# A change to a kernel

A Trainium2 kernel in raw Bass. Each change is traced through the code before it is run; then its result is given, and at the end why.

## The inputs

The reference program's inputs, by name, type and shape:

~~~text
L0_attn_x: float32 [4, 1024, 256]
L0_attn_wq: float32 [256, 256]
L0_attn_bq: float32 [256]
L0_attn_wk: float32 [256, 256]
L0_attn_bk: float32 [256]
L0_attn_wv: float32 [256, 256]
L0_attn_bv: float32 [256]
L0_attn_wo: float32 [256, 256]
L0_attn_bo: float32 [256]
L0_ffn_sg_w: float32 [512, 256]
L0_ffn_su_w: float32 [512, 256]
L0_ffn_sd_w: float32 [256, 512]
L0_ffn_router_w: float32 [8, 256]
L0_ffn_routing_bias: float32 [8]
L0_ffn_wg: float32 [8, 512, 256]
L0_ffn_wu: float32 [8, 512, 256]
L0_ffn_wd: float32 [8, 256, 512]
L1_attn_Wq: float32 [256, 256]
L1_attn_bq: float32 [256]
L1_attn_Wk: float32 [256, 64]
L1_attn_bk: float32 [64]
L1_attn_Wv: float32 [256, 64]
L1_attn_bv: float32 [64]
L1_attn_Wo: float32 [256, 256]
L1_attn_bo: float32 [256]
L1_ffn_gate_w: float32 [8, 256]
L1_ffn_W1: float32 [8, 384, 256]
L1_ffn_W2: float32 [8, 256, 192]
L1_ffn_Ws1: float32 [768, 256]
L1_ffn_Ws2: float32 [256, 384]
~~~

## The kernel

This version passes the check below. Parts that the changes do not touch are left out, as marked.

~~~python
import concourse.bass as bass
from concourse import mybir
from contextlib import ExitStack, contextmanager
F32 = mybir.dt.float32
F32R = mybir.dt.float32r
BF16 = mybir.dt.bfloat16
I32 = mybir.dt.int32
ALU = mybir.AluOpType
ACT = mybir.ActivationFunctionType
AX = mybir.AxisListType
P = 128
B, N, D = 4, 1024, 256
T = B * N // P
TB = N // P
KD = D // P
EPS = 1e-5
HEADS, DH = 16, 16
HPB = P // DH
NKV, GROUPS = 4, 4
F16 = mybir.dt.float16
QK_SCALE = 8.0
MAX_SCALE = 1024.0
def ge(eng, sem, value):
    if not (isinstance(value, int) and value <= 0):
        eng.wait_ge(sem, value)
# ... lines 26 to 32 left out
class Core:
    def __init__(self, nc, ctx):
# ... lines 35 to 40 left out
        self.ident = ctx.enter_context(nc.sbuf_tensor("ident", [P, P], F32))
        Phase.psum = ctx.enter_context(nc.psum_tensor("psum", [P, 8 * 512], F32))
class Phase:
# ... lines 44 to 49 left out
    def sb(self, name, shape, dt=F32):
        return self.ctx.enter_context(self.nc.sbuf_tensor(f"{self.name}_{name}", shape, dt))
    def ps(self, banks=1):
        first, self.next_bank = self.next_bank, self.next_bank + banks
        return self.psum[:, first * 512:(first + banks) * 512]
    def sem(self, name):
        sem = self.nc.alloc_semaphore(f"{self.name}_{name}")
        self.taken_semaphores.append(sem)
        return sem
# ... lines 59 to 61 left out
        ended, cls.taken_semaphores = cls.taken_semaphores, []
# ... lines 63 to 103 left out
class Stats:
    def __init__(self, ph, name):
        self.nc = ph.nc
        self.halves = ph.sb(f"{name}_halves", [P, T, 6])
# ... lines 108 to 112 left out
    def aggregate(self, dve, at, n, times, mean, factor):
        nc = self.nc
        halves = self.halves[:, bass.ds(at, n), :]
# ... lines 116 to 180 left out
        self.scale = scale / self.ONE
# ... lines 182 to 185 left out
        self.rows = ph.sb("bias_rows", [2, copies, width], F16)
# ... lines 187 to 215 left out
def projected_residual(core, name, wo_dram, bias_row, o_dram=None):
    nc = core.nc
    PAIRS = T // 2
    LEAD = 2
# ... lines 220 to 223 left out
    with Phase(nc, name) as ph:
# ... lines 225 to 241 left out
        turned, high, low, projected, kept = (ph.sem(n) for n in ("turned", "high", "low", "projected", "kept"))
# ... lines 243 to 249 left out
        with ph.block() as block:
# ... lines 251 to 279 left out
            def _(pe):
                def open_heads(p):
                    pe.wait_ge(loaded[p // 2 % 2], (p // 4 + 1) * 16 * NKV)
                    ge(pe, normalised, p - 1)
                    for t in range(2):
                        for kv in range(NKV):
                            at, qt = t * 512 + kv * P, 2 * (p % 2) + t
# ... lines 287 to 329 left out
            def _(act):
# ... lines 331 to 335 left out
                def keep(p):
                    act.wait_ge(projected, p + 1)
                    nc.scalar.activation(pair(core.y, p), halves_of(out_ps[p % BANKS]), ACT.Copy, scale=1.0 / OUT_SCALE)\
                        .then_inc(kept, 1)
                def scale(p):
                    act.wait_ge(shifted, next(n for n, (a, b) in enumerate(GROUPS_OF) if p < b) + 1)
                    for i in (2 * p, 2 * p + 1):
                        nc.scalar.activation(core.y[:, i, :], core.y[:, i, :], ACT.Identity,
                                             bias=shift_y[:, i:i + 1], scale=rstd_y[:, i:i + 1]).then_inc(scaled, 1)
# ... lines 345 to 357 left out
            def _(dve):
                def normalise(p):
                    dve.wait_ge(opened, p + 1)
                    heads = open_ps[p % 2][:, :].rearrange("p (h c) -> p h c", c=32)
                    nc.vector.reciprocal(recip[p % 2][:, :], heads[:, :, DH]).then_inc(recip_done, 1)
# ... lines 363 to 379 left out
                def variance(halves, mean2, at, factor):
                    first, second = halves[:, at, 0:3], halves[:, at, 3:6]
                    nc.vector.tensor_tensor(spread[:, at], first[:, :, 1], second[:, :, 1], ALU.subtract)
                    nc.vector.tensor_tensor(mean2[:, at], first[:, :, 1], second[:, :, 1], ALU.add)
                    nc.vector.tensor_tensor(var[:, at], first[:, :, 2], second[:, :, 2], ALU.add).then_inc(summed, 1)
# ... lines 385 to 433 left out
def linear_attention(core, qkv_high, qkv_low, bias_q_col, bias_kv_row, zero_drams):
    nc = core.nc
    G = 4
    GROUPS_B = TB // G
    with Phase(nc, "la") as ph:
# ... lines 439 to 448 left out
        kv = ph.sb("kv", [P, KD, P + HPB])
# ... lines 450 to 462 left out
        s = {n: ph.sem(n) for n in ("bias_in", "ones_set", "zeroed", "masks", "xhat_done", "turned",
# ... lines 464 to 481 left out
        with ph.block() as block:
# ... lines 483 to 493 left out
            def _(pool):
# ... lines 495 to 498 left out
                done = 2
                for m, pattern in ((head_mask, [[DH, HPB], [0, DH]]), (zcol_mask, [[DH, HPB]])):
                    view = m[:, :].rearrange("p (h c) -> p h c", c=DH) if m is head_mask else m[:, :]
                    neg = [[-st, n] for st, n in pattern]
                    pool.wait_ge(s["masks"], done)
                    nc.gpsimd.affine_select(out=view, in_=view, compare_op=ALU.is_ge, fill=0.0, base=0,
                                            pattern=neg, channel_multiplier=1).then_inc(s["masks"], 1)
                    pool.wait_ge(s["masks"], done + 1)
# ... lines 507 to 518 left out
            def _(dve):
# ... lines 520 to 543 left out
                def map_k(i, j):
                    dve.wait_ge(s["expd"], i + 1)
# ... lines 546 to 601 left out
            def _(act):
                act.wait_ge(s["bias_in"], 32)
                def high(i, w):
                    act.wait_ge(s["turned"], i + 1)
# ... lines 606 to 613 left out
                def parts_k(i, j):
                    act.wait_ge(s["linear"], i + 1)
                    ge(act, s["k_done"], i - 1)
                    nc.scalar.activation(k_exp[j][:, :, :], kv_lin[j][:, 0:KD, 0:P], ACT.Exp).then_inc(s["expd"], 1)
# ... lines 618 to 640 left out
            def _(pe):
                def turn(i, j):
# ... lines 643 to 647 left out
                    last.then_inc(s["turned"], 1)
# ... lines 649 to 678 left out
                def score(b, w):
                    i = b * TB + w
                    pe.wait_ge(s["kv_done"], b * KD + KD)
                    pe.wait_ge(s["q_done"], b * (GROUPS_B * KD) + (w // G + 1) * KD)
                    ge(pe, s["y_done"], i)
                    h, u = w // G, w % G
                    for k in range(KD):
                        last = nc.tensor.matmul(num[:, k, :], qT[h][:, k, u * P:(u + 1) * P], kv[:, k, :],
                                                start=True, stop=True)
                    last.then_inc(s["numer"], 1)
# ... lines 689 to 705 left out
class Norm:
    def __init__(self, ph, name, rstd):
        self.nc, self.rstd = ph.nc, rstd
        self.halves = ph.sb(f"{name}_halves", [P, T, 6])
# ... lines 710 to 712 left out
    def count(self, i, source):
        self.nc.vector.bn_stats(self.halves[:, i, :], source[:, i, :]).then_inc(self.counted, 1)
    def sums(self, dve, n, first, last):
        nc, at = self.nc, slice(first, last)
        halves = self.halves
# ... lines 718 to 720 left out
        nc.vector.tensor_tensor(self.var[:, at], halves[:, at, 2], halves[:, at, 5], ALU.add).then_inc(self.summed, 1)
# ... lines 722 to 731 left out
        nc, at = self.nc, slice(first, last)
# ... lines 733 to 738 left out
class AttentionInputs:
    def __init__(self, ph, q_dram, k_dram):
        self.q_dram, self.k_dram = q_dram, k_dram
        self.q_stack = [ph.sb(f"q_stack{h}", [P, HEADS, N // 2], F16) for h in range(2)]
        self.k_max = ph.sb("k_max", [P, NKV, N], F16)
        self.q_in = [[ph.nc.alloc_semaphore(f"q_in{h}{kv}") for kv in range(NKV)] for h in range(2)]
        self.kmax_in = [ph.nc.alloc_semaphore(f"kmax_in{kv}") for kv in range(NKV)]
    SIDES = (0, 64)
    def load_q(self, sp, b, h, kv):
        heads = slice(kv * GROUPS, (kv + 1) * GROUPS)
        for side in self.SIDES:
            for r, part in enumerate((0, 0, 1)):
                sp.dma_start(self.q_stack[h][side + r * DH:side + (r + 1) * DH, heads, :],
                             self.q_dram[part, kv * GROUPS * DH:(kv + 1) * GROUPS * DH,
                                         bass.ds(b * N + h * (N // 2), N // 2)]
                             .rearrange("(h d) t -> d h t", d=DH)).then_inc(self.q_in[h][kv], 16)
    def load_k(self, sp, dst, sems, b, kv):
        for side in self.SIDES:
            for r, part in enumerate((0, 1, 0)):
                sp.dma_start(dst[side + r * DH:side + (r + 1) * DH, kv, :],
                             self.k_dram[part, kv * DH:(kv + 1) * DH, bass.ds(b * N, N)]).then_inc(sems[kv], 16)
    def load_first(self, sp):
        for kv in range(NKV):
            self.load_k(sp, self.k_max, self.kmax_in, 0, kv)
            self.load_q(sp, 0, 0, kv)
class QKV:
    WIDTHS = (P, P, NKV * DH)
    def __init__(self, w_dram, bias_qk, bias_v, inputs, v_all):
        self.w_dram, self.bias_qk_row, self.bias_v_row = w_dram, bias_qk, bias_v
        self.inputs, self.q_dram, self.k_dram, self.v_all = inputs, inputs.q_dram, inputs.k_dram, v_all
def gathered_residual(core, name, y_rows, qkv=None, out_dram=None):
    nc = core.nc
    PAIRS = T // 2
    G = 4
# ... lines 773 to 775 left out
    GP = G * P
    VD = NKV * DH
    by_choice = y_rows[0:2 * B * N, :].rearrange("(c t p) d -> p c t d", c=2, p=P)
    with Phase(nc, name) as ph:
# ... lines 780 to 784 left out
        if qkv is not None:
# ... lines 786 to 798 left out
            (xhat_done, turned, high, low, projected, v_projected, high_kept, low_kept, v_kept, v_cleared,
             v_bias_in) = (ph.sem(n) for n in ("xhat_done", "turned", "high", "low", "projected", "v_projected",
# ... lines 801 to 814 left out
        with ph.block() as block:
            @block.sync
            def _(sp):
# ... lines 818 to 822 left out
                def store(g):
                    sp.wait_ge(low_kept, 3 * g + 3)
                    cols = slice(g * GP, (g + 1) * GP)
# ... lines 826 to 831 left out
                def store_out(g):
                    sp.wait_ge(x_ready, 2 * g + 2)
                    first = g * G % TB
# ... lines 835 to 860 left out
            def _(pool):
                if qkv is not None:
                    nc.gpsimd.memset(qkv.v_all[:, :, :, DH:32], 0.0).then_inc(v_cleared, 1)
                    bias.gpsimd_ones()
                    pool.wait_ge(v_cleared, 1)
                    nc.gpsimd.memset(qkv.v_all[:, :, :, DH:DH + 1], 1.0).then_inc(v_cleared, 1)
# ... lines 867 to 875 left out
            def _(pe):
                if qkv is None:
                    return
                def turn(p):
# ... lines 880 to 886 left out
                    last.then_inc(turned, 1)
                def project(g):
                    pe.wait_ge(low, 2 * g + 2)
                    j = g % 2
                    for m, width in enumerate(QKV.WIDTHS):
                        ge(pe, low_kept, 3 * (g - 2) + m + 1 if m < 2 else 3 * (g - 1) + m + 1)
                        cols, out = slice(m * P, m * P + width), projected_ps(g, m)
# ... lines 894 to 919 left out
            def _(act):
                def scale(g):
# ... lines 922 to 935 left out
                def raise_high(p):
                    g = p // 2
                    act.wait_ge(turned, p + 1)
# ... lines 939 to 943 left out
                def keep_high(g, m):
                    act.wait_ge(projected, 3 * g + m + 1)
                    ge(act, stored[g % 2], g // 2 * 96)
                    nc.scalar.activation(part_high[g % 2][m][0:QKV.WIDTHS[m], :], projected_ps(g, m), ACT.Copy,
                                         scale=QK_SCALE / W_SCALE).then_inc(high_kept, 1)
# ... lines 949 to 951 left out
                for g in range(NG + DRAIN):
# ... lines 953 to 955 left out
                    if 1 <= g <= NG:
                        scale(g - 1)
# ... lines 958 to 966 left out
            def _(dve):
# ... lines 968 to 979 left out
                def lower(p):
# ... lines 981 to 983 left out
                    at = slice(p % 2 * 2 * P, (p % 2 + 1) * 2 * P)
# ... lines 985 to 989 left out
                def keep_low(g, m):
                    dve.wait_ge(high_kept, 3 * g + m + 1)
                    ge(dve, stored[g % 2], g // 2 * 96)
                    rows = slice(0, QKV.WIDTHS[m])
                    nc.vector.scalar_tensor_tensor(out=part_low[g % 2][m][rows, :], in0=projected_ps(g, m),
                                                   scalar=QK_SCALE / W_SCALE, in1=part_high[g % 2][m][rows, :],
                                                   op0=ALU.mult, op1=ALU.subtract).then_inc(low_kept, 1)
                def keep_v(g):
# ... lines 998 to 1001 left out
                    nc.vector.scalar_tensor_tensor(
                        out=qkv.v_all[:, g * G:(g + 1) * G, :, 0:DH],
                        in0=v_ps[:, 0:G * VD].rearrange("p (t h d) -> p t h d", t=G, d=DH), scalar=1.0 / W_SCALE,
                        in1=bias_v[:, :].rearrange("p (h d) -> p h d", d=DH).unsqueeze(1)
                        .to_broadcast([P, G, NKV, DH]), op0=ALU.mult, op1=ALU.add).then_inc(v_kept, 1)
                for g in range(NG + DRAIN):
                    if g == 1 and qkv is not None:
                        weights.vector_low(dve)
                        bias.vector_rows(dve, core.ident)
# ... lines 1011 to 1014 left out
                            add_second(p)
                    if 1 <= g <= NG:
                        for p in pairs_of(g - 1):
                            add(p)
                    if g < NG:
                        dve.wait_ge(added, 2 * g + 2)
                        for i in tiles_of(g):
                            y_norm.count(i, core.y)
                    if qkv is not None and 2 <= g < NG + 2:
                        for p in pairs_of(g - 2):
                            lower(p)
                    if qkv is not None and 1 <= g <= NG:
                        dve.wait_ge(x_ready, 2 * g)
                        for i in tiles_of(g - 1):
                            x_norm.count(i, core.x)
                    if qkv is not None and g >= 3:
                        for m in range(3):
                            keep_low(g - 3, m)
                        keep_v(g - 3)
                    if qkv is not None and 1 <= g <= NG:
                        x_norm.sums(dve, g - 1, (g - 1) * G, g * G)
                    if g < NG:
                        y_norm.sums(dve, g, g * G, (g + 1) * G)
def softmax_attention(core, inputs, v_all, o_dram):
    nc = core.nc
    QU = N // 2
    QT = QU // P
    QUH = QU // 2
# ... lines 1043 to 1339 stand in the diff
WORD = 8
W_SCALE = 64.0
H_SCALE = 16.0
def split_scaled(core, name, parts):
    nc = core.nc
    with Phase(nc, name) as ph:
        stage = ph.sb("stage", [P, 2, 2048])
        loaded = [ph.sem("loaded0"), ph.sem("loaded1")]
        high_done, low_done = ph.sem("high_done"), ph.sem("low_done")
        def staged(i):
            src = parts[i][0]
            flat = stage[0:src.shape[0], i % 2, 0:src.shape[1] * (src.shape[2] if len(src.shape) == 3 else 1)]
            return flat.rearrange("p (k f) -> p k f", k=src.shape[1]) if len(src.shape) == 3 else flat
        with ph.block() as block:
            @block.sync
            def _(sp):
                for i, (src, _, _) in enumerate(parts):
                    ge(sp, low_done, i - 1)
                    sp.dma_start(staged(i), src).then_inc(loaded[i % 2], 16)
            @block.scalar
            def _(act):
                for i, (_, high, _) in enumerate(parts):
                    act.wait_ge(loaded[i % 2], 16 * (i // 2 + 1))
                    nc.scalar.activation(high, staged(i), ACT.Copy, scale=W_SCALE).then_inc(high_done, 1)
            @block.vector
            def _(dve):
                for i, (_, high, low) in enumerate(parts):
# ... lines 1367 to 1369 left out
class Weights:
    PARTS = 4
    PART = 1024
    def __init__(self, ph, n, F):
        self.n, self.F, self.KF = n, F, -(-F // P)
        self.ROWS = F // self.KF
        self.UP, self.DOWN = KD * 2 * F, self.KF * D
        self.all = ph.sb("all", [P, n, 2 * (self.UP + self.DOWN)], F16)
    def up(self, half, e, k, first, last):
        at = half * self.UP + k * 2 * self.F
        return self.all[:, e, at + first:at + last]
    def down(self, half, e, k):
        at = 2 * self.UP + half * self.DOWN + k * D
        return self.all[0:self.ROWS, e, at:at + D]
    def part_shape(self, u):
        return (P, 2 * self.F) if u < 2 else (self.ROWS, self.KF // 2 * D)
    def part_source(self, up_dram, down_dram, e, u):
        if u < 2:
            return up_dram[e, u * P:(u + 1) * P, :].unsqueeze(1)
        rows = self.KF // 2 * self.ROWS
        return down_dram[e, (u - 2) * rows:(u - 1) * rows, :].rearrange("(k p) d -> p k d", p=self.ROWS)
    def part(self, half, e, u):
        rows, cols = self.part_shape(u)
        at = half * self.UP + u * 2 * self.F if u < 2 else 2 * self.UP + half * self.DOWN + (u - 2) * cols
        return self.all[0:rows, bass.ds(e, 1), at:at + cols].rearrange("p e f -> p (e f)")
    def parts(self, up_dram, down_dram):
        out = []
        for e in range(self.n):
            up = [self.all[:, e, half * self.UP:(half + 1) * self.UP].rearrange("p (k f) -> p k f", k=KD)
                  for half in range(2)]
            down = [self.all[0:self.ROWS, e, 2 * self.UP + half * self.DOWN:2 * self.UP + (half + 1) * self.DOWN]
                    .rearrange("p (k d) -> p k d", k=self.KF) for half in range(2)]
            out.append((up_dram[e, :, :].rearrange("(k p) f -> p k f", p=P), up[0], up[1]))
            out.append((down_dram[e, :, :].rearrange("(k p) d -> p k d", p=self.ROWS), down[0], down[1]))
        return out
def shared_expert(core, name, w, x_rows, r, w_next, next_dram, filled):
    nc = core.nc
    F, KF = w.F, w.KF
# ... lines 1408 to 1412 left out
    with Phase(nc, name) as ph:
        x_in = [ph.sb(f"x_in{j}", [P, 2, ROW]) for j in range(UNROLL)]
        xt = [[ph.sb(f"xt_{x}{j}", [P, KD, P], F16) for x in ("high", "low")] for j in range(2)]
        gate = [ph.sb(f"gate{j}", [P, KF * P]) for j in range(2)]
        hidden = [ph.sb(f"hidden{j}", [P, KF * P]) for j in range(2)]
        ht = [[ph.sb(f"ht_{x}{j}", [P, KF * P], F16) for x in ("high", "low")] for j in range(2)]
# ... lines 1419 to 1428 left out
        def staged_part(u):
            rows, cols = w_next.part_shape(u)
            return stage[0:rows, u % 2, 0:cols]
# ... lines 1432 to 1445 left out
        with ph.block() as block:
# ... lines 1447 to 1455 left out
            def _(pool):
                if filled is not None:
                    for zeros_out, count in filled:
                        pool.wait_ge(zeros_out, count)
# ... lines 1460 to 1474 left out
            def _(act):
                def high(i, j):
                    act.wait_ge(s["x_turned"], i + 1)
                    ge(act, s["lined"], i - 1)
                    nc.scalar.activation(xt[j][0][:, :, :], xt_ps[j][:, 0:D].rearrange("p (k t) -> p k t", k=KD),
                                         ACT.Copy).then_inc(s["xt_high"], 1)
                def again(i, w, k):
# ... lines 1482 to 1484 left out
                    nc.scalar.activation(x_in[j][:, 1, 0:D], x_in[j][:, 0, 0:D], ACT.Copy).then_inc(s["x_again"], 1)
# ... lines 1486 to 1490 left out
                def hidden_high(i, j):
                    act.wait_ge(s["hidden_done"], i + 1)
                    ge(act, s["downed"], i - 1)
                    nc.scalar.activation(ht[j][0][:, :], hidden[j][:, :], ACT.Copy).then_inc(s["h_high"], 1)
# ... lines 1495 to 1612 left out
def routed_experts(core, name, w, x_rows, y_rows, expert_of):
    nc = core.nc
    F, KF, ROWS = w.F, w.KF, w.ROWS
    n = SLOT_TILES - 1
    ended = Phase.ended_semaphores()
    WIDE = 2 * F <= 512
    ROWS_HELD = 8
    with Phase(nc, name) as ph:
# ... lines 1621 to 1637 left out
        with ph.block() as block:
# ... lines 1639 to 1645 left out
            def _(pool):
                nc.clear_and_free_semaphores(ended)
# ... lines 1648 to 1681 left out
            def _(dve):
# ... lines 1683 to 1694 left out
                def hidden_low(i, j):
                    dve.wait_ge(s["ht_high"], i + 1)
                    ge(dve, s["downed"], i - 1)
                    nc.vector.tensor_tensor(ht[j][1][0:ROWS, :, :], blocks(ht_ps[0:ROWS, 0:KF * P]),
                                            ht[j][0][0:ROWS, :, :], ALU.subtract).then_inc(s["ht_low"], 1)
# ... lines 1700 to 1721 left out
            def _(pe):
# ... lines 1723 to 1749 left out
                def line_up(i, j, e):
# ... lines 1751 to 1753 left out
                    cols = 2 * F if WIDE else F
                    three(lin_ps[j][:, 0:cols], lambda a, k: xt[j][a][:, k, :],
                          lambda b, k: w.up(b, e, k, 0, cols), KD).then_inc(s["lined"], 1)
# ... lines 1757 to 1795 left out
def route(core, name, r, normalise, bias_row):
    nc = core.nc
    with Phase(nc, name) as ph:
# ... lines 1799 to 1805 left out
        both = ph.sb("both", [P, T, E])
        before = ph.sb("before", [P, P])
# ... lines 1808 to 1822 left out
        expd = ph.sb("expd", [P, T, E])
# ... lines 1824 to 1828 left out
        with ph.block() as block:
# ... lines 1830 to 1834 left out
            def _(pool):
                nc.gpsimd.memset(ones[:, :], 1.0).then_inc(masks, 1)
                nc.gpsimd.memset(before[:, :], 1.0).then_inc(masks, 1)
# ... lines 1838 to 1841 left out
                nc.gpsimd.iota(r.row_of, pattern=[[P, T], [B * N, 2]], base=0, channel_multiplier=1).then_inc(masks, 1)
# ... lines 1843 to 1853 left out
            def _(act):
                act.wait_ge(exp_ready, 1)
                nc.scalar.activation(expd[:, :, :], shifted[:, :, :], ACT.Exp).then_inc(exp_done, 1)
# ... lines 1857 to 1934 left out
def router_logits(core, name, router, logits):
    nc = core.nc
    G = 2
    NG = T // G
    with Phase(nc, name) as ph:
# ... lines 1940 to 1943 left out
        s = {n: ph.sem(n) for n in ("xhat_done", "turned", "high", "low", "logged", "kept")}
        with ph.block() as block:
            @block.tensor
            def _(pe):
                def turn(g, j):
# ... lines 1949 to 1955 left out
                    last.then_inc(s["turned"], 1)
# ... lines 1957 to 1980 left out
            def _(act):
                def high(g, j):
                    act.wait_ge(s["turned"], g + 1)
                    ge(act, s["logged"], g - 1)
                    nc.scalar.activation(xt[j][0][:, :, :], turn_ps[j][:, :].rearrange("p (k t) -> p k t", t=P),
                                         ACT.Copy).then_inc(s["high"], 1)
# ... lines 1987 to 2036 left out
def build(nc, a, out):
    ctx = ExitStack()
    with ctx:
        Phase.taken_semaphores = []
        core = Core(nc, ctx)
# ... lines 2042 to 2056 left out
        q_dram = nc.dram_tensor("q_scratch", (2, D, B * N), F16, kind="Internal").ap()
        k_dram = nc.dram_tensor("k_scratch", (2, NKV * DH, B * N), F16, kind="Internal").ap()
        o_dram = nc.dram_tensor("o_scratch", (2 * B, NKV, P, N // 2), F32, kind="Internal").ap()
        with mixture(core, nc, "m0", 512, 512, True, a["router0"], a["bias_r0"], a["up0s"], a["down0s"], a["up0"],
                     a["down0"], x_rows[0], y_rows, filled) as r, Phase(nc, "v") as ph:
            v_all = ph.sb("v_all", [P, T, NKV, 32])
            inputs = AttentionInputs(ph, q_dram, k_dram)
# ... lines 2064 to 2108 left out
~~~

## The check

Each version is built for the chip and then run in the instruction-level simulator with its race detector on. The run must end, and the outputs must be finite and agree with the reference within bounds. A version can fail by a data race, a semaphore race, a deadlock, NaN or inf, wrong values, a read of memory that it has not written, or a refusal by the build. The simulator fills memory that was never written with NaN and refuses most reads of bytes that still belong to an earlier tile. The race detector takes semaphore waits and drains, with what follows from them, as order. Queue order serves between TensorE's matmuls and transposes, except in the row-tile case below; on another engine it does not order a compute instruction's write after an earlier compute instruction's read, whatever the distance. It also counts as data races, when nothing orders them, two engines on one PSUM bank and 32-partition quadrant, reads included; two matmuls from different row tiles of one tiling mode into one bank and quadrant; and two Pool instructions in which different Q7 cores both read or both write the same 16 partitions, the cores being counted from each operand's start partition. A wait on an engine's compute instruction covers its earlier compute instructions. Most reads of SBUF or PSUM bytes last written under another tensor's name are refused, padding included.

## Change 1, to the kernel above

~~~diff
--- before.py
+++ after.py
@@ -1043,297 +1043,228 @@
     KT = N // P
     ROWS = 3 * DH
     SIDES = (0, 64)
-    STEPS = NKV * KT
-    MAXES = HEADS * QT
-    KV_MAXES = GROUPS * QT
-    AHEAD = 4
-    BLOCK_STEPS = STEPS // 2
-    EACH = MAXES // STEPS
-    HALF = HEADS // 2
-    BATCH_EXPS = 2 * 4 * STEPS
-    WEIGHED = NKV * (KT - 1)
+    UNITS = 2 * B
+    BLOCKS = UNITS * NKV
+    BLOCK_MAXES = GROUPS * QT
+    BLOCK_EXPS = GROUPS * KT
+    EACH = BLOCK_MAXES // KT
+    LEAD = 2 * BLOCK_MAXES
+    MAX_AT = 20
+    BATCH_EXPS = 2 * NKV * BLOCK_EXPS
+    WEIGHED = KT - 1
+    MAX_IN = 16 * len(SIDES) * QT
     ended = Phase.ended_semaphores()
+    def place(n):
+        return n // (2 * NKV), n // NKV % 2, n % NKV
     with Phase(nc, "sa") as ph:
         q_stack, k_max = inputs.q_stack, inputs.k_max
         k_main = ph.sb("k_main", [P, NKV, N], F16)
         v_now = ph.sb("v_now", [P, KT, NKV, 32])
         probs = [ph.sb(f"probs{j}", [P, QU]) for j in range(16)]
-        row_max = [ph.sb(f"row_max{h}", [P, QT, HEADS]) for h in range(2)]
-        max_row = ph.sb("max_row", [HALF, QU], F16)
+        row_max = [ph.sb(f"row_max{j}", [P, QT, 32]) for j in range(2)]
+        max_half = [ph.sb(f"max_half{j}", [P, P], F16) for j in range(2)]
         o_sb = [ph.sb(f"o_sb{j}", [P, QU]) for j in range(2)]
         st_ps = [ph.ps() for j in range(3)]
         mx_ps = [ph.ps(2) for j in range(2)]
         o_ps = ph.ps()
         q_in, kmax_in = inputs.q_in, inputs.kmax_in
         kmain_in = [ph.sem(f"kmain_in{kv}") for kv in range(NKV)]
-        max_in = [[ph.sem(f"max_in{h}{half}") for half in range(2)] for h in range(2)]
-        s = {n: ph.sem(n) for n in ("pads", "v_in", "max_scored",
-                                    "maxed", "turned", "max_kept", "scored",
-                                    "expd", "weighted0", "weighted1", "o_kept", "o_out0", "o_out1")}
-        def unit_before(b, h):
-            return (b, 0) if h == 1 else (b - 1, 1)
-        def unit_after(b, h):
-            return (b, 1) if h == 0 else (b + 1, 0)
-        def block_beside(step):
-            half = (step + AHEAD) // BLOCK_STEPS + 1
-            return half >= 2, half % 2 * (MAXES // 2) + (step + AHEAD) % BLOCK_STEPS * EACH
-        EARLY = block_beside(0)[1]
-        def bank_of(h, n):
-            at = (h * (4 * STEPS) + n) % BATCH_EXPS
+        max_in = [ph.sem(f"max_in{j}") for j in range(2)]
+        o_out = [ph.sem(f"o_out{j}") for j in range(2)]
+        s = {n: ph.sem(n) for n in ("cleared", "pads", "v_in", "max_scored", "maxed", "turned", "max_rounded",
+                                    "scored", "expd", "weighted0", "weighted1", "o_kept")}
+        def bank_of(n):
+            at = n % BATCH_EXPS
             return 1 if at == BATCH_EXPS - 1 else at % 3
-        def bank_free(h, n):
-            return -1 if (h * (4 * STEPS) + n) % BATCH_EXPS in (1, BATCH_EXPS - 1) else -2
+        def bank_free(n):
+            return n - 1 if n % BATCH_EXPS in (1, BATCH_EXPS - 1) else n - 2
         with ph.block() as block:
             @block.gpsimd
             def _(pool):
-                nc.clear_and_free_semaphores(ended)
+                for j in range(2):
+                    nc.gpsimd.memset(row_max[j][:, :, :], 0.0).then_inc(s["cleared"], 1)
+                pool.wait_ge(s["cleared"], 2)
                 for side in SIDES:
                     nc.gpsimd.memset(k_main[side + 32:side + 64, :, :], -MAX_SCALE).then_inc(s["pads"], 1)
+                nc.clear_and_free_semaphores(ended)
+                pool.wait_ge(s["pads"], 2)
                 def load_v(b, kv):
-                    nc.gpsimd.tensor_copy(v_now[:, :, kv, :], v_all[:, bass.ds(b * KT, KT), kv, :]).then_inc(s["v_in"], 1)
-                def store_o(b, h, kv):
-                    done = b * (2 * NKV) + h * NKV + kv
-                    pool.wait_ge(s["o_kept"], done + 1)
-                    pool.dma_start(o_dram[b, h, kv, :, :], o_sb[kv % 2][:, :]).then_inc(s[f"o_out{kv % 2}"], 16)
-                def batch(b, last):
-                    for h in range(2):
-                        for kv in range(NKV):
-                            store_o(b, h, kv)
-                            if h == 1 and not last:
-                                load_v(b + 1, kv)
-                pool.wait_ge(s["pads"], 2)
+                    nc.gpsimd.tensor_copy(v_now[:, :, kv, :], v_all[:, b * KT:(b + 1) * KT, kv, :])\
+                        .then_inc(s["v_in"], 1)
+                def round_maxima(n):
+                    ge(pool, max_in[n % 2], MAX_IN * (n // 2))
+                    nc.gpsimd.tensor_scalar(max_half[n % 2][:, :], o_sb[n % 2][:, 0:P], 1.0 / MAX_SCALE, 1.0,
+                                            ALU.mult, ALU.mult).then_inc(s["max_rounded"], 1)
+                def store_o(n):
+                    b, h, kv = place(n)
+                    pool.dma_start(o_dram[b, h, kv, :, :], o_sb[n % 2][:, :]).then_inc(o_out[n % 2], 16)
                 for kv in range(NKV):
                     load_v(0, kv)
-                with pool.Fori(0, B - 1) as b:
-                    batch(b, False)
-                batch(B - 1, True)
+                for n in range(BLOCKS + 2):
+                    pool.wait_ge(s["o_kept"], n + 1)
+                    if n < BLOCKS:
+                        round_maxima(n)
+                    if n >= 2:
+                        store_o(n - 2)
+                        b, h, kv = place(n - 2)
+                        if h == 1 and b + 1 < B:
+                            load_v(b + 1, kv)
                 for j in range(2):
-                    pool.wait_ge(s[f"o_out{j}"], 16 * NKV * B)
+                    pool.wait_ge(o_out[j], 16 * (BLOCKS // 2))
             @block.sync
             def _(sp):
-                def put_maxima(b, h, half):
-                    heads = slice(half * HALF, (half + 1) * HALF)
-                    sp.wait_ge(s["max_kept"], b * 4 + (h * 2 + half + 1))
+                def put_maxima(n):
+                    b, h, kv = place(n)
+                    sp.wait_ge(s["max_rounded"], n + 1)
                     for side in SIDES:
-                        sp.dma_start(q_stack[h][side + ROWS:side + ROWS + 1, heads, :], max_row[:, :])\
-                            .then_inc(max_in[h][half], 16)
-                def after_main(b, h, kv):
-                    sp.wait_ge(s["scored"], b * (2 * 4 * STEPS) + h * (4 * STEPS) + (kv + 1) * (4 * KT))
-                def after_maxima(b, kv):
-                    sp.wait_ge(s["maxed"], b * (2 * MAXES) + MAXES + (kv + 1) * KV_MAXES)
-                def batch(b, last):
-                    def queries(h, kv):
-                        if not last:
-                            after_main(b, h, kv)
-                            inputs.load_q(sp, b + 1, h, kv)
-                    def keys(kv):
-                        if not last:
+                        for qt in range(QT):
+                            sp.dma_start(q_stack[h][side + ROWS:side + ROWS + 1, kv * GROUPS:(kv + 1) * GROUPS,
+                                                    qt * P:(qt + 1) * P],
+                                         max_half[n % 2][32 * qt + MAX_AT:32 * qt + MAX_AT + GROUPS, :])\
+                                .then_inc(max_in[n % 2], 16)
+                def after_scores(n):
+                    b, h, kv = place(n)
+                    if b + 1 < B:
+                        sp.wait_ge(s["scored"], (n + 1) * BLOCK_EXPS)
+                        inputs.load_q(sp, b + 1, h, kv)
+                        if h == 1:
                             inputs.load_k(sp, k_main, kmain_in, b + 1, kv)
-                    def max_keys(kv):
-                        if not last:
-                            after_maxima(b, kv)
-                            inputs.load_k(sp, k_max, kmax_in, b + 1, kv)
-                    queries(0, 0)
-                    put_maxima(b, 0, 1)
-                    queries(0, 1)
-                    max_keys(0)
-                    queries(0, 2)
-                    max_keys(1)
-                    put_maxima(b, 1, 0)
-                    queries(0, 3)
-                    max_keys(2)
-                    queries(1, 0)
-                    keys(0)
-                    max_keys(3)
-                    put_maxima(b, 1, 1)
-                    queries(1, 1)
-                    keys(1)
-                    queries(1, 2)
-                    keys(2)
-                    if not last:
-                        put_maxima(b + 1, 0, 0)
-                    queries(1, 3)
-                    keys(3)
+                def after_maxima(n):
+                    b, h, kv = place(n)
+                    if h == 1 and b + 1 < B:
+                        sp.wait_ge(s["maxed"], (n + 1) * BLOCK_MAXES)
+                        inputs.load_k(sp, k_max, kmax_in, b + 1, kv)
                 sp.wait_ge(s["pads"], 2)
                 for kv in range(NKV):
                     inputs.load_k(sp, k_main, kmain_in, 0, kv)
                     inputs.load_q(sp, 0, 1, kv)
-                put_maxima(0, 0, 0)
-                with sp.Fori(0, B - 1) as b:
-                    batch(b, False)
-                batch(B - 1, True)
+                put_maxima(0)
+                for n in range(BLOCKS):
+                    if n >= 1:
+                        after_scores(n - 1)
+                    if n + 1 < BLOCKS:
+                        after_maxima(n + 1)
+                        put_maxima(n + 1)
             @block.tensor
             def _(pe):
-                def maximum(b, h, m, half):
-                    count = b * (2 * MAXES) + h * MAXES + m
+                def maximum(m, half):
+                    n, at = m // BLOCK_MAXES, m % BLOCK_MAXES
+                    b, h, kv = place(n)
+                    head, qt, side = kv * GROUPS + at // QT, at % QT, SIDES[half]
                     if half == 0:
-                        if m % KV_MAXES == 0:
-                            pe.wait_ge(q_in[h][m // KV_MAXES], b * 96 + 96)
+                        if at == 0:
+                            pe.wait_ge(q_in[h][kv], (b + 1) * 96)
                             if h == 0:
-                                pe.wait_ge(kmax_in[m // KV_MAXES], b * 96 + 96)
-                        ge(pe, s["maxed"], count - 1)
-                        if m % (MAXES // 2) == 0:
-                            ge(pe, s["max_kept"], b * 4 + (h * 2 + m // (MAXES // 2) - 3))
-                    head, qt, side = m // QT, m % QT, SIDES[half]
+                                pe.wait_ge(kmax_in[kv], (b + 1) * 96)
+                            ge(pe, s["turned"], n - 1)
+                        ge(pe, s["maxed"], m - 1)
                     nc.tensor.matmul(mx_ps[m % 2][:, half * 512:(half + 1) * 512],
                                      q_stack[h][side:side + ROWS, head, qt * P:(qt + 1) * P],
-                                     k_max[side:side + ROWS, head // GROUPS, half * 512:(half + 1) * 512],
+                                     k_max[side:side + ROWS, kv, half * 512:(half + 1) * 512],
                                      start=True, stop=True).then_inc(s["max_scored"], 1)
-                def turn_maxima(b, h, half, bank, exps):
-                    pe.wait_ge(s["maxed"], b * (2 * MAXES) + h * MAXES + (half + 1) * (MAXES // 2))
-                    ge(pe, s["expd"], exps)
+                def turn_maxima(n):
+                    pe.wait_ge(s["maxed"], (n + 1) * BLOCK_MAXES)
+                    if n < 2:
+                        pe.wait_ge(s["cleared"], 2)
+                        ge(pe, s["o_kept"], n)
                     for qt in range(QT):
-                        last = nc.tensor.transpose(st_ps[bank][0:HALF, qt * P:(qt + 1) * P],
-                                                   row_max[h][:, qt, half * HALF:(half + 1) * HALF],
-                                                   core.ident[:, :])
+                        last = nc.tensor.matmul(o_ps[32 * qt:32 * qt + 32, 0:P], row_max[n % 2][:, qt, :],
+                                                core.ident[:, :], start=(n < 2), stop=True,
+                                                tile_position=(0, 32 * qt))
                     last.then_inc(s["turned"], 1)
-                def weigh(b, h, step, part):
-                    kv, kt = step // KT, step % KT
-                    n0 = b * (2 * 4 * STEPS) + h * (4 * STEPS) + 4 * step
+                def weigh(step, part):
+                    n, kt = step // KT, step % KT
+                    b, h, kv = place(n)
                     if part == 0:
                         if kt == 0 and h == 0:
                             pe.wait_ge(s["v_in"], b * NKV + (kv + 1))
-                        pe.wait_ge(s["expd"], n0 + 4)
+                        pe.wait_ge(s["expd"], GROUPS * step + 4)
                         if kt == 0:
-                            ge(pe, s["o_kept"], b * (2 * NKV) + h * NKV + kv)
+                            pe.wait_ge(s["o_kept"], n + 2)
                     cols = slice(0, QU) if kt == 0 else slice(part * QUH, (part + 1) * QUH)
+                    closing = kt == KT - 1 and part == 1 and n + 2 >= BLOCKS
                     for g in range(GROUPS):
                         last = nc.tensor.matmul(o_ps[32 * g:32 * g + 32, cols], v_now[:, kt, kv, :],
-                                                probs[(4 * step + g) % 16][:, cols],
-                                                start=(kt == 0), stop=(kt == KT - 1 and part == 1),
-                                                tile_position=(0, 32 * g))
+                                                probs[(GROUPS * step + g) % 16][:, cols],
+                                                start=(kt == 0), stop=closing, tile_position=(0, 32 * g))
                     last.then_inc(s[f"weighted{part}"], 1)
-                def weigh_before(b, h, step, back, part, first):
+                def weigh_back(step, back, part):
                     if step >= back:
-                        weigh(b, h, step - back, part)
-                    elif not first:
-                        weigh(*unit_before(b, h), STEPS + step - back, part)
-                def unit(b, h, first=False, last=False):
-                    for step in range(STEPS):
-                        kv, kt = step // KT, step % KT
-                        after = unit_after(b, h)
-                        ahead, m = block_beside(step)
-                        halves = [] if ahead and last else [(*(after if ahead else (b, h)), m + u, half)
-                                                            for u in range(EACH) for half in range(2)]
-                        if step % (STEPS // 2) == 0:
-                            pe.wait_ge(max_in[h][step // (STEPS // 2)], b * 32 + 32)
-                        if kt == 0 and h == 0:
-                            pe.wait_ge(kmain_in[kv], b * 96 + 96)
-                        if step == BLOCK_STEPS - AHEAD + 1:
-                            pe.wait_ge(s["max_kept"], b * 4 + h * 2 + 2)
-                        if step == STEPS - AHEAD + 1 and not last:
-                            pe.wait_ge(s["max_kept"], b * 4 + h * 2 + 3)
-                        count = b * (2 * 4 * STEPS) + h * (4 * STEPS) + 4 * step
-                        for half in halves[0:2]:
-                            maximum(*half)
-                        for g in range(GROUPS):
-                            if g == 1:
-                                weigh_before(b, h, step, 2, 0 if kt == 2 else 1, first)
-                            if g == 3 and kt != 1:
-                                weigh_before(b, h, step, 1, 0, first)
-                            n = 4 * step + g
-                            rows = slice(SIDES[g % 2], SIDES[g % 2] + ROWS + 1)
-                            ge(pe, s["expd"], count + (g + bank_free(h, n)))
-                            nc.tensor.matmul(st_ps[bank_of(h, n)][:, :],
-                                             k_main[rows, kv, kt * P:(kt + 1) * P],
-                                             q_stack[h][rows, kv * GROUPS + g, :], start=True, stop=True)\
-                                .then_inc(s["scored"], 1)
-                            if g in (1, 2) and halves:
-                                maximum(*halves[g + 1])
-                        if step == BLOCK_STEPS - AHEAD:
-                            turn_maxima(b, h, 1, bank_of(h, 4 * step + 4), count + 2)
-                        if step == STEPS - AHEAD and not last:
-                            turn_maxima(*after, 0, bank_of(h, 4 * step + 4), count + 2)
-                    if last:
-                        weigh(b, h, STEPS - 2, 1)
-                        weigh(b, h, STEPS - 1, 0)
-                        weigh(b, h, STEPS - 1, 1)
-                for m in range(MAXES // 2):
+                        weigh(step - back, part)
+                def score(step, g):
+                    n, kt = step // KT, step % KT
+                    b, h, kv = place(n)
+                    at = GROUPS * step + g
+                    rows = slice(SIDES[g % 2], SIDES[g % 2] + ROWS + 1)
+                    if g == 0 and kt == 0:
+                        pe.wait_ge(max_in[n % 2], MAX_IN * (n // 2 + 1))
+                        if h == 0:
+                            pe.wait_ge(kmain_in[kv], (b + 1) * 96)
+                    ge(pe, s["expd"], bank_free(at))
+                    nc.tensor.matmul(st_ps[bank_of(at)][:, :], k_main[rows, kv, kt * P:(kt + 1) * P],
+                                     q_stack[h][rows, kv * GROUPS + g, :], start=True, stop=True)\
+                        .then_inc(s["scored"], 1)
+                for m in range(LEAD):
+                    if m == BLOCK_MAXES + EACH:
+                        turn_maxima(0)
                     for half in range(2):
-                        maximum(0, 0, m, half)
-                turn_maxima(0, 0, 0, 0, 0)
-                pe.wait_ge(s["max_kept"], 1)
-                for m in range(MAXES // 2, EARLY):
-                    for half in range(2):
-                        maximum(0, 0, m, half)
-                def batch(b, first=False, last=False):
-                    unit(b, 0, first=first)
-                    unit(b, 1, last=last)
-                batch(0, first=True)
-                with pe.Fori(1, B - 1) as b:
-                    batch(b)
-                batch(B - 1, last=True)
+                        maximum(m, half)
+                for step in range(BLOCKS * KT):
+                    kt = step % KT
+                    halves = [(LEAD + EACH * step + u, half) for u in range(EACH) for half in range(2)]
+                    if halves[0][0] >= BLOCKS * BLOCK_MAXES:
+                        halves = []
+                    for half in halves[0:2]:
+                        maximum(*half)
+                    for g in range(GROUPS):
+                        if g == 1:
+                            weigh_back(step, 2, 0 if kt == 2 else 1)
+                            if kt == 1 and step // KT + 1 < BLOCKS:
+                                turn_maxima(step // KT + 1)
+                        if g == 3 and kt != 1:
+                            weigh_back(step, 1, 0)
+                        score(step, g)
+                        if g in (1, 2) and halves:
+                            maximum(*halves[g + 1])
+                weigh(BLOCKS * KT - 2, 1)
+                weigh(BLOCKS * KT - 1, 0)
+                weigh(BLOCKS * KT - 1, 1)
             @block.scalar
             def _(act):
-                def keep_maxima(b, h, half, bank):
-                    before = b * 4 + (h * 2 + half)
-                    act.wait_ge(s["turned"], before + 1)
-                    if half == 1:
-                        act.wait_ge(max_in[h][0], b * 32 + 32)
-                    elif h == 1:
-                        act.wait_ge(max_in[0][1], b * 32 + 32)
-                    else:
-                        ge(act, max_in[1][1], b * 32)
-                    nc.scalar.activation(max_row[:, :], st_ps[bank][0:HALF, 0:QU], ACT.Copy, scale=1.0 / MAX_SCALE)\
-                        .then_inc(s["max_kept"], 1)
-                def keep_o(b, h, kv):
-                    done = b * (2 * NKV) + h * NKV + kv
-                    act.wait_ge(s["weighted1"], b * (2 * WEIGHED) + h * WEIGHED + (kv + 1) * (KT - 1))
-                    ge(act, s[f"o_out{kv % 2}"], (b * NKV + h * (NKV // 2) + kv // 2) * 16)
-                    nc.scalar.activation(o_sb[kv % 2][:, :], o_ps[:, :], ACT.Copy).then_inc(s["o_kept"], 1)
-                def unit(b, h, first=False, last=False):
-                    for step in range(STEPS):
-                        for g in range(GROUPS):
-                            if g == 1 and step % KT == 1:
-                                if step >= KT:
-                                    keep_o(b, h, step // KT - 1)
-                                elif not first:
-                                    keep_o(*unit_before(b, h), NKV - 1)
-                            n = 4 * step + g
-                            count = b * (2 * 4 * STEPS) + h * (4 * STEPS) + n
-                            act.wait_ge(s["scored"], count + 1)
-                            if g == 0:
-                                before = h * STEPS + step - 3
-                                ge(act, s["weighted1"], b * (2 * WEIGHED) + (before - (before + KT - 1) // KT))
-                                ge(act, s["weighted0"], b * (2 * STEPS) + before)
-                            nc.scalar.activation(probs[n % 16][:, :], st_ps[bank_of(h, n)][:, :], ACT.Exp,
-                                                 scale=0.25 / (QK_SCALE * QK_SCALE))\
-                                .then_inc(s["expd"], 1)
-                        if step == BLOCK_STEPS - AHEAD:
-                            keep_maxima(b, h, 1, bank_of(h, 4 * step + 4))
-                        if step == STEPS - AHEAD and not last:
-                            keep_maxima(*unit_after(b, h), 0, bank_of(h, 4 * step + 4))
-                    if last:
-                        keep_o(b, h, NKV - 1)
-                def batch(b, first=False, last=False):
-                    unit(b, 0, first=first)
-                    unit(b, 1, last=last)
-                keep_maxima(0, 0, 0, 0)
-                batch(0, first=True)
-                with act.Fori(1, B - 1) as b:
-                    batch(b)
-                batch(B - 1, last=True)
+                def keep(n):
+                    if n < BLOCKS:
+                        act.wait_ge(s["turned"], n + 1)
+                    if n >= 2:
+                        act.wait_ge(s["weighted1"], (n - 1) * WEIGHED)
+                        act.wait_ge(s["max_rounded"], n - 1)
+                    ge(act, o_out[n % 2], 16 * ((n - 2) // 2))
+                    cols = slice(0, P if n < 2 else QU)
+                    nc.scalar.activation(o_sb[n % 2][:, cols], o_ps[:, cols], ACT.Copy).then_inc(s["o_kept"], 1)
+                def exponential(step, g):
+                    at = GROUPS * step + g
+                    act.wait_ge(s["scored"], at + 1)
+                    if g == 0:
+                        past = step - 3
+                        ge(act, s["weighted1"], past - (past + KT - 1) // KT)
+                        ge(act, s["weighted0"], past)
+                    nc.scalar.activation(probs[at % 16][:, :], st_ps[bank_of(at)][:, :], ACT.Exp,
+                                         scale=0.25 / (QK_SCALE * QK_SCALE)).then_inc(s["expd"], 1)
+                keep(0)
+                for step in range(BLOCKS * KT):
+                    for g in range(GROUPS):
+                        if g == 1 and step % KT == 1:
+                            keep(step // KT + 1)
+                        exponential(step, g)
+                keep(BLOCKS + 1)
             @block.vector
             def _(dve):
-                def maximum(b, h, m):
-                    dve.wait_ge(s["max_scored"], b * (4 * MAXES) + h * (2 * MAXES) + (2 * m + 2))
-                    nc.vector.tensor_reduce(row_max[h][:, m % QT, m // QT:m // QT + 1], mx_ps[m % 2][:, :], AX.X,
+                dve.wait_ge(s["cleared"], 2)
+                for m in range(BLOCKS * BLOCK_MAXES):
+                    n, at = m // BLOCK_MAXES, m % BLOCK_MAXES
+                    dve.wait_ge(s["max_scored"], 2 * m + 2)
+                    column = MAX_AT + at // QT
+                    nc.vector.tensor_reduce(row_max[n % 2][:, at % QT, column:column + 1], mx_ps[m % 2][:, :], AX.X,
                                             ALU.max).then_inc(s["maxed"], 1)
-                def unit(b, h, last=False):
-                    for step in range(STEPS):
-                        ahead, first = block_beside(step)
-                        if not (ahead and last):
-                            for m in range(first, first + EACH):
-                                maximum(*(unit_after(b, h) if ahead else (b, h)), m)
-                def batch(b, last=False):
-                    unit(b, 0)
-                    unit(b, 1, last=last)
-                for m in range(EARLY):
-                    maximum(0, 0, m)
-                batch(0)
-                with dve.Fori(1, B - 1) as b:
-                    batch(b)
-                batch(B - 1, last=True)
 E = 8
 SLOT_TILES = 2 * T + E
 ROW = D + 2
~~~

### Trace

1. Hunk by hunk (a single hunk, `softmax_attention`), taken in parts.
 - Constants: BLOCKS=32, BLOCK_MAXES=16, BLOCK_EXPS=32, EACH=2, LEAD=32, WEIGHED=7, MAX_IN=128, MAX_AT=20, BATCH_EXPS=256.
 - Buffers: `row_max` becomes 2×[P,4,32] F32, and `max_row` becomes `max_half` 2×[P,P] F16. The PSUM allocation is unchanged: 3+4+1=8 banks.
 - Semaphores: `cleared`, `max_rounded`, `max_in[2]`, `o_out[2]`; `max_kept` is gone.
 - Pool: memsets of `row_max`, the clear of `ended` moved, `round_maxima`, `store_o(n-2)`, `load_v`.
 - Sync: `put_maxima` in eight DMAs, `after_scores`, `after_maxima`.
 - PE: `turn_maxima` now goes into `o_ps`; `weigh`, `score`, all unrolled.
 - ACT: `keep(n)` and `exponential`. DVE: a flat loop of 512 maxima.

2. Space. `row_max` plus the maxima row took 512+1024 bytes per partition; the new pair takes 1024+512. There is no growth. Semaphores go from 21 to 20.

3. Pool start. The pad memsets start at partitions 32 and 96, while the `row_max` memsets start at 0, so different Q7 cores write partitions 32-63. `pool.wait_ge(s["cleared"], 2)` stands between them. The next start-0 instruction, `load_v`, follows `pool.wait_ge(s["pads"], 2)`. The pads cover 32-63 and 96-127, which are disjoint. The clear touches only the semaphores in `ended`, captured before this phase allocates. The body of that helper is left out; the move crosses no use of those semaphores in the printed lines.

4. Is the new matmul legal and right? `row_max[n % 2][:, qt, :]` is [128,32] F32 and the identity is [128,128] F32. The output is `o_ps[32*qt:32*qt+32, 0:P]` at column tile 32·qt, the shape of `weigh`'s operands. All 128 rows are used, so no second row tile meets the bank. DVE writes columns 20..23 of `row_max`; the others are zero from the memset, waited through `cleared`. Output row 32qt+20+g is head g for the 128 queries of qt. `put_maxima` reads exactly `32*qt+MAX_AT : +GROUPS` into heads `kv*GROUPS...` and columns `qt*P...`. The mapping agrees, and four rows into [1,4,128] match in element order.

5. Does turning with `start=False` damage or lose attention sums? For n≥2, `turn_maxima(n)` is issued at step 8(n-1)+1, g=1, after `weigh_back(step, 2, 1)`, which is kt=7 part 1 of block n-2. That block's kt=0 matmul started over all 512 columns in each quadrant, so the bits are set and the turn adds, as the Trainium skill's PSUM page states. Rows 0..19 receive exact zeros. Rows 17..31 of the weighted result are zero because `v_all[..., DH:32]` was set to 0 and only column DH to 1, so rows 20..23 hold 0 + max. For n=0,1 `start` is true and `keep` reads only `0:P`, all of it written on 128 partitions. Blocks 30 and 31 get no turn, and `closing` supplies their stop.

6. Could a quadrant be read without a stop on some columns? The turn's stop sits on matmuls that write only columns 0:128, while `keep` reads 512. In the old code the stop sat on columns 256:512 only and all 512 were read, so stop coverage narrower than the read is not itself the fault. By the Trainium skill's PSUM page `last_mm` has no effect on the data or bits, so the values do not depend on it.

7. `o_ps` ownership. `weigh` of block j at kt=0 waits `o_kept` ≥ j+2, so keep(j+1), which read block j-1, is complete. keep(n) waits `turned` ≥ n+1 and `weighted1` ≥ 7(n-1), exactly blocks 0..n-2. turn(1) waits `o_kept` ≥ 1, after keep(0). For n≥2 the preceding `weigh` already carried the wait. No engine overlaps PE in this bank.

8. `row_max` reuse. Block n's first maximum waits `turned` ≥ n-1, so turn(n-2) has finished reading. DVE writes only after `max_scored` ≥ 2m+2, which follows that wait. Is this a self-deadlock on PE? Block n starts at step 8(n-2), and turn(n-2) was issued at step 8(n-3)+1. For n=2, turn(0) is at m=18 of the lead. Both are earlier, so it closes. turn(n) needs `maxed` ≥ 16(n+1); at step 8(n-1)+1 the maxima issued reach m=16n+18, above the needed 16n+15.

9. `mx_ps`: maximum m waits `maxed` ≥ m-1, so m-2 is reduced. The halves lie in separate banks, each always with the same side. This closes.

10. `o_sb` and `max_half`. keep(n) overwrites `o_sb[n%2]` after `max_rounded` ≥ n-1 (round n-2 done) and `o_out` ≥ 16((n-2)//2). For n=4 that is 16, the store of block 0. For n=33 it is 240, being blocks 1..29, fifteen stores; `max_rounded` ≥ 32 is reachable since rounds 0..31 exist. `round_maxima(n)` waits `max_in` ≥ 128(n//2): n=2 waits 128, all eight DMAs of block 0. No later DMA on that semaphore can be issued before that wait. Final `o_out` is 256 each, sixteen stores.

11. `q_stack` row side+48. The DMA for block n of the next batch must follow the scores of block n-8. Sync waited for those in `after_scores(n-8)` several trips before `put_maxima(n)`. `load_q` follows `scored` ≥ 32(n+1), and the block's maxima are earlier PE matmuls. `load_k` into `k_max` follows `maxed`; into `k_main` it follows `scored` at h=1. `score` waits `max_in[n%2]` ≥ 128(n//2+1) in full.

12. `v_now`. The replacement for batch b+1 is made after keep(n) of a h=1 block n-2, so its weighing is finished. `weigh` waits `v_in` ≥ 4b+kv+1. Block 8 needs 5; that copy follows keep(6), issued at ACT step 41, long before PE step 66.

13. `st_ps` banks. at=255 takes bank 1, last used by 253, and waits `expd` ≥ 254. at=257 takes bank 1 and waits 256. at=256 takes bank 0, last used by 252, and waits 254. Ordinary trips wait at-2, which covers at-3. All close. `probs`: step 4 waits `weighted0` ≥ 1 and `weighted1` ≥ 0, and step 0 is weighed whole in part 0.

14. Cycle hunt at start. PE's lead holds turn(0), at m=18; then keep(0), round(0) and put(0) give `max_in[0]`=128 and score(0) goes. At step 1, PE scores g=0, turns block 1, and goes on to g=1. ACT does exp(1,0), then keep(1). Pool round(1) and put(1) precede step 8. Middle, n'=8: PE step 65 weighs step 63, whose exponentials are done, and turns 9; ACT keep(9) waits `turned` 10. Sync's `after_scores(7)` waits 256, reached at step 63, before put(9), which PE needs only at step 72. For the maxima of block 8, `kmax_in[0]` ≥ 192 is needed at step 48; `after_maxima(4)` issued it in trip 3 once `maxed` was 80. Last: maxima stop at step 239 with m=511, turn(31) is at step 241 waiting 512, and keep(33) waits `weighted1` 224 = 32·7. No cycle is found.

15. Values. Pool multiplies by 1/1024 into F16, as ACT did; the other rows of `max_half` are finite and unread. Stored `o` rows 20..23 now hold maxima. The printed consumer reads column DH of each 32; its numerator read is left out, though it has no use for rows above 16.

16. Weighing. No fault was reached. The riskiest access is the turn into a live `o_ps` bank with `start=False`. It is closed by `weigh`'s `start=(kt == 0)` over all columns beforehand, and by `pe.wait_ge(s["o_kept"], n + 2)` afterwards. The remaining doubt is the unseen consumer and the semaphore helper. The forecast is a pass.

Verdict before the run: it passes the check (chance of passing: 87 in 100).

### Result

The version passed the check. It also gave the right result on a Trainium2 chip.

## Why change 1 passed

A near version failed with a data race:

~~~text
RaceCondition: Serialization hazard (Pool instruction with Q7 core 2 writing SBUF partitions 32-47 then Pool instruction with Q7 core 0 writing SBUF partitions 32-47): the earlier instruction is Pool instruction #252 and engine Pool is only synchronized with Pool instructions through #250 when the current instruction issues; two Q7 cores both reading, or both writing, the same 16 SBUF partitions at the same time can corrupt data and hang the Pool engine (seen on trn2 hardware). Make the Pool engine wait for the earlier instruction's completion before it issues the current one.
Earlier instruction:
[cut]
~~~

From that version to this one:

~~~diff
--- before.py
+++ after.py
@@ -1084,7 +1084,9 @@
                 for j in range(2):
                     nc.gpsimd.memset(row_max[j][:, :, :], 0.0).then_inc(s["cleared"], 1)
+                pool.wait_ge(s["cleared"], 2)
                 for side in SIDES:
                     nc.gpsimd.memset(k_main[side + 32:side + 64, :, :], -MAX_SCALE).then_inc(s["pads"], 1)
                 nc.clear_and_free_semaphores(ended)
+                pool.wait_ge(s["pads"], 2)
                 def load_v(b, kv):
                     nc.gpsimd.tensor_copy(v_now[:, :, kv, :], v_all[:, b * KT:(b + 1) * KT, kv, :])\
~~~

The easiest place to break is the start of the Pool queue. The new memsets of `row_max` start at partition 0, so core 2 writes partitions 32-47. The first `k_main` memset starts at partition 32, where core 0 writes the same partitions. The tensors differ, but the rule concerns two cores on the same 16 partitions at one time. That rule comes from the message.

`pool.wait_ge(s["cleared"], 2)` makes both row memsets complete first. The near version lacked it, and its message names core 2 then core 0 writing 32-47, with earlier instruction #252 and Pool synchronised only through #250. Those cores fit a `row_max` memset, which starts at 0, followed by the first `k_main` memset, which starts at 32; the message does not say which of the two `row_max` memsets is #252.

In the reverse order, the added `pool.wait_ge(s["pads"], 2)` stands between the pad memsets and `load_v`, which starts at 0. The message does not reach that pair; no run of a version lacking only that wait is shown. The kernel before the change had no `row_max` memset and had the pads wait before `load_v`.

The turn into live `o_ps` also holds. `weigh` has started all 512 columns, rows 17..31 are zero there, and `start=False` adds the maxima to rows 20..23, as the Trainium skill's PSUM page states.

The trace in hindsight. The forecast was right. Step 3 decided it: it named partitions 32-63 under different cores and found a wait in each direction; the near version lacks the first, and its message is about that pair. Steps 5, 7, 8 and 10 close the shared use of `o_ps`, `row_max` and `o_sb`; their counts recompute (16n+18, 240, 128). Step 3 rests partly on the left-out body behind `clear_and_free_semaphores`, and step 15 on the left-out consumer of `o_dram`; the passing run settles both doubts for the simulator, and the correct chip result supports the values there.

To carry over. When a change adds a Pool instruction beside ones with another start partition, map each operand's partitions to Q7 cores from its own start, even across unrelated tensors, and look for a completion wait in both directions.
